# A change to a kernel

A Trainium2 kernel in Tile. Each change is traced through the code before it is run; then its result is given, and at the end why.

## The inputs

From the reference program:

~~~python
kernel_name = 'mk_xattn_seq_d2_seqx_r2_c9be3d'
~~~

The reference program's inputs, by name, type and shape:

~~~text
x: float32 [8, 100, 512]
ctx_1024: float32 [8, 722, 512]
L0_xattn_wq: float32 [512, 512]
L0_xattn_bq: float32 [512]
L0_xattn_wk: float32 [512, 512]
L0_xattn_bk: float32 [512]
L0_xattn_wv: float32 [512, 512]
L0_xattn_bv: float32 [512]
L0_xattn_wo: float32 [512, 512]
L0_xattn_bo: float32 [512]
L0_xattn_ln1_g: float32 [512]
L0_xattn_ln1_b: float32 [512]
L0_xattn_ln2_g: float32 [512]
L0_xattn_ln2_b: float32 [512]
L0_xattn_w1: float32 [512, 2048]
L0_xattn_b1: float32 [2048]
L0_xattn_w2: float32 [2048, 512]
L0_xattn_b2: float32 [512]
L1_xattn_Wq: float32 [512, 1024]
L1_xattn_Wk: float32 [512, 1024]
L1_xattn_Wv: float32 [512, 1024]
L1_xattn_Wfc: float32 [1024, 512]
L1_xattn_gamma: float32 [512]
L1_xattn_beta: float32 [512]
~~~

## The kernel

This version passes the check below. Parts that the changes do not touch are left out, as marked.

~~~python
from contextlib import ExitStack
import concourse.bass as bass
import concourse.tile as tile
from concourse import mybir
from concourse._compat import with_exitstack
from concourse.masks import make_identity
F32 = mybir.dt.float32
F16 = mybir.dt.float16
I32 = mybir.dt.int32
AF = mybir.ActivationFunctionType
ALU = mybir.AluOpType
AX = mybir.AxisListType
B, SQ, SK, E, FF = 8, 100, 722, 512, 2048
KC = E // 128
HALF = SK // 2
NCH = 6
ROWS = [128, 128, 128, 128, 128, SK - 640]
SQP = 112
TERMS = ((0, 0), (0, 1), (1, 0))
GROUPS = ((0, 6), (6, 11), (11, 16))
MS = 2.0 ** 15
@with_exitstack
# ... lines 23 to 26 left out
):
    nc = tc.nc
    const = ctx.enter_context(tc.tile_pool(name="const", bufs=1))
    pool = ctx.enter_context(tc.tile_pool(name="work", bufs=2))
    setup = ExitStack()
    sp = setup.enter_context(tc.tile_pool(name="setup", bufs=1))
    dram = ctx.enter_context(tc.tile_pool(name="scratch", bufs=1, space=bass.MemoryType.DRAM))
    ps_s = ctx.enter_context(tc.tile_pool(name="ps_s", bufs=2, space=bass.MemoryType.PSUM))
    ps_o = ctx.enter_context(tc.tile_pool(name="ps_o", bufs=1, space=bass.MemoryType.PSUM))
    ps_m = ctx.enter_context(tc.tile_pool(name="ps_m", bufs=1, space=bass.MemoryType.PSUM))
    ps_p = ctx.enter_context(tc.tile_pool(name="ps_p", bufs=2, space=bass.MemoryType.PSUM))
    ones = const.tile([128, 128], F32, name="ones")
    nc.vector.memset(ones, 1.0)
    ident = const.tile([128, 128], F32, name="ident")
    make_identity(nc, ident)
    ident16 = const.tile([128, 128], F16, name="ident16")
    nc.vector.tensor_copy(ident16, ident)
    mvt = [const.tile([128, NCH, 2], F32, name=f"mv_{i}") for i in range(2)]
    for t in mvt:
        nc.vector.memset(t, 0.0)
    STG = [const.tile([128, 768], F32, name=f"stage_{i}") for i in range(3)]
    P16 = [t.bitcast(F16).rearrange("p (t k) -> p t k", t=2)[:SQP] for t in STG]
    PT = [const.tile([128, 12, 128], F16, name=f"pt_{i}") for i in range(4)]
    P32 = [const.tile([128, SK], F32, name=f"p32_{i}") for i in range(2)]
    KSR = [const.tile([128, 4, 768], F16, name=f"ks_{i}") for i in range(4)]
    HL = [const.tile([128, 2 * E], F16, name=f"hl_{i}") for i in range(3)]
    for t in HL:
        nc.vector.memset(t[64:128], 0.0)
    WRES = {n: const.tile([128, 2, KC, E], F16, name=f"wres_{i}") for i, n in enumerate(("k", "v", "q", ("v", 0)))}
    WRES["k", 0], WRES["v", 1], WRES["k", 1] = WRES["q"], WRES["v"], WRES["k"]
    NM = [const.tile([SQ, 98], F16, name=f"nm_{i}") for i in range(2)]
    def clear_padding0():
        for t in NM:
            nc.gpsimd.memset(t, 0.0)
        for t in PT:
            nc.gpsimd.memset(t[:, :, SQ:128], 0.0)
        for t in KSR:
            nc.sync.dma_start(out=t[96:98].rearrange("p a b -> p (a b)"), in_=MSD)
            nc.gpsimd.memset(t[:, :, SK:], 0.0)
    def clear_padding1():
        for t in P16:
            nc.gpsimd.memset(t[96:SQP], 0.0)
            nc.gpsimd.memset(t[:, :, SK:768], 0.0)
    counters = {}
    def ring(name, tiles):
        i = counters.get(name, 0)
        counters[name] = i + 1
        return tiles[i % len(tiles)]
    def cols(ap, n, name, q=None):
        t = const.tile([128, n], F32, name=name)
        (q or nc.scalar).dma_start(out=t, in_=ap.rearrange("(c p) -> p c", p=128))
        return t
# ... lines 79 to 82 left out
    def psum(shape=(128, 512)):
        return ps_p.tile(list(shape), F32, tag="pp", name="pp")
    def psum_misc():
        return ps_m.tile([128, 512], F32, tag="pm", name="pm")
    def small(n=1, dt=F32, tag="sm"):
        return pool.tile([128, n], dt, tag=f"{tag}{n}", name=f"{tag}{n}", bufs=4)
    def pow2(s, inv, u, k, n):
        t = small(n, I32, "pa")
        nc.vector.tensor_single_scalar(t, u.bitcast(I32), 23, ALU.logical_shift_right)
        t2 = small(n, I32, "pb")
        nc.vector.tensor_scalar(t2, t, 1, None, ALU.add)
        nc.vector.tensor_single_scalar(t, t2, 1, ALU.logical_shift_right)
        nc.vector.tensor_scalar(t2, t, -1, 205 - k, ALU.mult, ALU.add)
        nc.vector.tensor_single_scalar(s.bitcast(I32), t2, 23, ALU.logical_shift_left)
        if inv is not None:
            nc.vector.tensor_scalar(t, t2, -1, 254, ALU.mult, ALU.add)
            nc.vector.tensor_single_scalar(inv.bitcast(I32), t, 23, ALU.logical_shift_left)
    def rsqrt(v, eps, n, p=128, scale=1.0):
        a = small(n, tag="ra")
        nc.vector.tensor_scalar(a[:p], v, eps, None, ALU.add)
# ... lines 103 to 118 left out
    def colsum(src, n, p=128):
        ps = psum_misc()
        nc.tensor.matmul(out=ps[:, :n], lhsT=ones[:p, :], rhs=src, start=True, stop=True)
        return ps[:, :n]
    def split(hi, lo, src, on_act=False):
        if on_act:
            nc.scalar.copy(hi, src)
        else:
            nc.vector.tensor_copy(hi, src)
        nc.gpsimd.tensor_tensor(lo, src, hi, ALU.subtract)
    XS = 4.0
    SC = const.tile([128, 2, 33], F32, name="SC")
    IO, I1, I2, IQ, IK, IV, IF = 0, 1, 9, 17, 21, 25, 29
    def weighted_rows(raw, c, acc=None):
        acc = acc or nat()[:, : raw.shape[2]]
        nc.vector.tensor_scalar(acc, raw[:, 0, :], c[:, 0:1], None, ALU.mult)
        for kc in range(1, KC):
            nc.vector.scalar_tensor_tensor(acc, raw[:, kc, :], c[:, kc : kc + 1], acc, ALU.mult, ALU.add)
        return acc
    def bias_cols(dst, raw, bcol, add):
        n = raw.shape[2] // 128
        if n == 4:
            ps = ps_o.tile([128, 512], F32, tag="O", name="bo")
# ... lines 142 to 153 left out
    sig0 = const.tile([128, 1], F32, name="sig0")
    inv0 = const.tile([128, 3], F32, name="inv0")
    raw0, bias0, w0, bscaled, scale0 = {}, {}, {}, {}, {}
    def load0(name, w):
        raw0[name] = sp.tile([128, KC, E], F32, tag="raw", name=f"raw_{name}", bufs=3)
        nc.sync.dma_start(out=raw0[name], in_=w.rearrange("(c p) n -> p c n", p=128))
    def bias_of(name, bc):
        bb = const.tile([128, KC], F32, name=f"bias_{name}")
        bias_cols(bb, raw0[name], b1lc, bc)
        bias0[name] = bb
        if name != "v":
            bscaled[name] = const.tile([128, KC], F32, name=f"bs_{name}")
            nc.vector.tensor_scalar(bscaled[name], bb, scale0[name], None, ALU.mult)
    gb = const.tile([128, KC], F32, name="gb")
    gm = const.tile([128, KC], F32, name="gm")
# ... lines 169 to 171 left out
    nc.vector.tensor_tensor(gm, gm, b1lc, ALU.max)
    nc.vector.tensor_tensor(gb, gb, gm, ALU.add)
    def weight0(i, name, bc=None):
        r = raw0[name]
        u = small(8, tag="u0")
        w = WRES[name]
        for kc in range(KC):
            nc.scalar.activation(w[:, 0, kc, :], r[:, kc, :], AF.Square, scale=gb[:, kc : kc + 1], accum_out=u[:, kc : kc + 1])
        nc.vector.tensor_tensor(u[:, KC:], bc, bc, ALU.mult)
        us = small(2, tag="us")
        nc.vector.tensor_reduce(us, colsum(u, 8).rearrange("p (a c) -> p a c", c=KC), AX.X, ALU.add)
        ut = small(1, tag="ut")
        nc.vector.scalar_tensor_tensor(ut, us[:, 0:1], float(E), us[:, 1:2], ALU.mult, ALU.add)
        nc.vector.tensor_scalar(ut, ut, 3.0, None, ALU.mult)
        s = const.tile([128, 1], F32, name=f"s_{name}")
        pow2(s, inv0[:, i : i + 1], ut, 0, 1)
        gs = small(4, tag="gs")
        nc.vector.tensor_scalar(gs, g1c, s, 1.0 / XS, ALU.mult, ALU.mult)
        for kc in range(KC):
            if name != "v":
                split_piece(w[:, 0, kc, :], w[:, 1, kc, :], r[:, kc, :], gs[:, kc : kc + 1])
            else:
                nc.scalar.activation(r[:, kc, :], r[:, kc, :], AF.Copy, scale=gs[:, kc : kc + 1])
                split(w[:, 0, kc, :], w[:, 1, kc, :], r[:, kc, :], True)
        w0[name] = w
        scale0[name] = s
    def split_piece(dst_hi, dst_lo, raw, s):
        nc.scalar.activation(dst_hi, raw, AF.Copy, scale=s)
        nc.vector.scalar_tensor_tensor(dst_lo, raw, s, dst_hi, ALU.mult, ALU.subtract)
    QD0 = dram.tile([E, 2, B * SQ], F16, name="QD0")
    QD1 = dram.tile([2 * E, 2, B * SQ], F16, name="QD1")
    WOS = dram.tile([KC, 128, 2, E], F16, name="WOS")
    MSD = dram.tile([2, 3072], F16, name="MSD")
    W1S = dram.tile([FF // 128, 128, KC, 2, 128], F16, name="W1S")
    W2S = dram.tile([FF // 128, 128, 2, E], F16, name="W2S")
    WQS = dram.tile([8, 128, KC, 2, 128], F16, name="WQS")
    WFS = dram.tile([8, 128, 2, E], F16, name="WFS")
    X1 = dram.tile([B, SQ, E], F32, name="X1")
    X2 = dram.tile([B, SQ, E], F32, name="X2")
    def nat():
        return pool.tile([128, E], F32, tag="nat", name="nat", bufs=4)
    def hlt():
        return ring("hl", HL)
    def xs():
        return more.tile([SQ, E], F32, tag="xs", name="xs", bufs=4)
    def wst():
        return more.tile([128, 1024], F16, tag="wst", name="wst", bufs=4)
    def brow(row):
        t = xs()
        nc.sync.dma_start(out=t, in_=row.partition_broadcast(SQ))
        return t
    ucol = const.tile([128, B], F32, name="ucol")
    ctxT = {}
    def prep0(b):
        def group(g):
            if g == 0:
                ctxT[0, b] = pool.tile([128, 8, 736], F16, tag="ctxT", name="ctxT")
            T = ctxT[0, b]
            mv = mvt[b % 2]
            ts = []
            for c in range(3 * g, 3 * g + 3):
                n = ROWS[c]
                t = nat()
                nc.sync.dma_start(out=t[:n], in_=cx[b, c * 128 : c * 128 + n, :])
# ... lines 236 to 253 left out
    def prep_first(xT0):
        T = ctxT[0, 0] = pool.tile([128, 8, 736], F16, tag="ctxT", name="ctxT")
        mv = sp.tile([128, 8, 2], F32, name="mv8")
        nc.vector.memset(mv, 0.0)
        src = [cx[0, c * 128 : c * 128 + ROWS[c], :] for c in range(NCH)] + [x[0], x[1]]
        to = [T[:, :, c * 128 : c * 128 + (ROWS[c] + 15) // 16 * 16] for c in range(NCH)]
# ... lines 260 to 272 left out
        for c, t in enumerate(ts):
# ... lines 274 to 278 left out
            eng.tensor_tensor(h[:n, E:], t[:n], h[:n, :E], ALU.subtract)
            nc.sync.dma_start_transpose(to[c], h[: to[c].shape[2]])
        m2 = small(6, tag="m2")
        nc.vector.tensor_tensor(m2, mv[:, :NCH, 0], mv[:, :NCH, 0], ALU.mult)
        nc.vector.tensor_tensor(m2, m2, mv[:, :NCH, 1], ALU.add)
        nc.vector.tensor_reduce(ucol[:, 0:1], m2, AX.X, ALU.max)
    sc1 = const.tile([128, B], F32, name="sc1")
    isc1 = const.tile([128, B], F32, name="isc1")
    def ctx_scales():
        ps = colsum(ucol, B)
        u = small(B)
        nc.vector.tensor_scalar(u, ps, float(E), None, ALU.mult)
        pow2(sc1, isc1, u, 8, B)
    def prep1(b):
        def chunk(c):
            if c == 0:
                ctxT[1, b] = pool.tile([128, 8, 736], F16, tag="ctxT", name="ctxT")
            T = ctxT[1, b]
            n = ROWS[c]
            t = nat()
            nc.sync.dma_start(out=t[:n], in_=cx[b, c * 128 : c * 128 + n, :])
            h = hlt()
            s = sc1[:n, b : b + 1]
            nc.scalar.activation(h[:n, :E], t[:n], AF.Copy, scale=s)
            nc.vector.scalar_tensor_tensor(h[:n, E:], t[:n], s, h[:n, :E], ALU.mult, ALU.subtract)
            m = (n + 15) // 16 * 16
            nc.sync.dma_start_transpose(T[:, :, c * 128 : c * 128 + m], h[:m])
        return [(0.7, lambda c=c: chunk(c)) for c in range(NCH)]
    Vt, KSt, QSt = {}, {}, {}
    def unit_of(u):
        return (0, u, 0) if u < B else (1, (u - B) // 2, (u - B) % 2)
    w1res = {}
    def proj_v(u):
        L, b, hf = unit_of(u)
        def chunk(c):
            if c == 0:
                Vt[u] = pool.tile([128, NCH, 1056], F16, tag="V", name="V")
                if L == 0:
                    nc.gpsimd.memset(Vt[u].rearrange("p c (h e) -> p c h e", e=66)[:, :, :, 64:65], 1.0)
            hd = 32 if L == 0 else 64
            if L == 0:
                V = Vt[u].rearrange("p c (h e) -> p c h e", e=66)
                hi, lo = V[:, :, :, 32:64], V[:, :, :, 0:32]
            else:
                V = Vt[u][:, :, :1024].rearrange("p c (h t d) -> p c h t d", t=2, d=hd)
                hi, lo = V[:, :, :, 0, :], V[:, :, :, 1, :]
            w = w0["v"] if L == 0 else w1res["v", hf]
            T = ctxT[L, b]
            n = ROWS[c]
            ps = psum()
            for i, (a, w_) in enumerate(TERMS):
                for kc in range(KC):
                    nc.tensor.matmul(
                        out=ps[:n], lhsT=T[:, a * KC + kc, c * 128 : c * 128 + n], rhs=w[:, w_, kc, :],
                        start=(i == 0 and kc == 0), stop=(i == 2 and kc == KC - 1))
            pv = ps[:n].rearrange("p (h d) -> p h d", d=hd)
            nc.scalar.copy(hi[:n, c], pv)
            nc.vector.tensor_tensor(lo[:n, c], pv, hi[:n, c], ALU.subtract)
        return [(2.6, lambda c=c: chunk(c)) for c in range(NCH)]
    def load_q(u, oc=None):
        L, b, hf = unit_of(u)
        if L == 0:
            if u not in QSt:
                QSt[u] = pool.tile([128, 16, SQ], F16, tag="QS", name="QS")
            q = QSt[u]
            src = QD0.rearrange("(g d) t k -> d g t k", d=32)
            hs = slice(0, 16) if oc is None else slice(4 * oc, 4 * oc + 4)
            for r, t in enumerate((0, 0, 1)):
                nc.sync.dma_start(out=q[32 * r : 32 * r + 32, hs], in_=src[:, hs, t, b * SQ : (b + 1) * SQ])
        else:
            q = pool.tile([128, 16, SQ], F16, tag="QS", name="QS").rearrange("p (t h) q -> p t h q", t=2)
            src = QD1.rearrange("(g d) t k -> d g t k", d=64)
            for r in range(2):
                for t in range(2):
                    nc.sync.dma_start(
                        out=q[64 * r : 64 * r + 64, t],
                        in_=src[:, 8 * hf : 8 * hf + 8, t, b * SQ : (b + 1) * SQ])
            QSt[u] = q
    def proj_k(u):
        L, b, hf = unit_of(u)
        kn = {}
        def piece(oc, j):
            w = w0["k"] if L == 0 else w1res["k", hf]
            T = ctxT[L, b]
            if j == 0:
                kn[oc] = pool.tile([128, 2, SK], F16, tag="KN", name="KN", bufs=2)
            K = kn[oc]
            ps = psum()
            sl = slice(j * HALF, (j + 1) * HALF)
            for i, (a, w_) in enumerate(TERMS):
                for kc in range(KC):
                    nc.tensor.matmul(
                        out=ps[:, :HALF], lhsT=w[:, w_, kc, oc * 128 : (oc + 1) * 128], rhs=T[:, a * KC + kc, sl],
                        start=(i == 0 and kc == 0), stop=(i == 2 and kc == KC - 1))
            if L == 0:
                bias = bscaled["k"][:, oc : oc + 1]
                nc.scalar.activation(K[:, 0, sl], ps[:, :HALF], AF.Identity, bias=bias)
                nc.vector.scalar_tensor_tensor(K[:, 1, sl], ps[:, :HALF], bias, K[:, 0, sl], ALU.add, ALU.subtract)
            else:
                nc.scalar.copy(K[:, 0, sl], ps[:, :HALF])
                nc.vector.tensor_tensor(K[:, 1, sl], ps[:, :HALF], K[:, 0, sl], ALU.subtract)
            if j == 1:
                stack(oc)
        def stack(oc):
            K = kn[oc]
            if L == 0:
                KSt[u, oc] = KS = ring("ks", KSR)
                KD = dram.tile([128, 2, SK], F16, tag="KD", name="KD", bufs=4)
                nc.sync.dma_start(out=KD, in_=K)
                src = KD.rearrange("(h d) t k -> d h t k", d=32)
                for r in range(3):
                    nc.sync.dma_start(out=KS[32 * r : 32 * r + 32, :, :SK], in_=src[:, :, r % 2, :])
            else:
                if oc % 2 == 0:
                    KSt[u, oc // 2] = ring("ks", KSR)
                KS = KSt[u, oc // 2]
                for j in range(2):
                    for t in range(2):
                        nc.sync.dma_start(
                            out=KS[64 * t : 64 * t + 64, 2 * (oc % 2) + j, :SK], in_=K[64 * j : 64 * j + 64, t, :])
            if u == 0:
                load_q(u, oc)
            elif oc == 3:
                load_q(u)
        return [(2.0, lambda oc=oc, j=j: piece(oc, j)) for oc in range(4) for j in range(2)]
    sums, Ot, On = {}, {}, {}
    fo = const.tile([128, 2, 8], F32, name="fo")
    sig1 = const.tile([128, 4, B], F32, name="sig1")
    def scores(u, h):
        L, b, hf = unit_of(u)
        S = ps_s.tile([128, 2, 512], F32, tag="S", name="S")
        KS, q = KSt[u, h // 4], QSt[u]
        for j in range(2):
            sl = slice(j * HALF, (j + 1) * HALF)
            if L == 0:
                nc.tensor.matmul(
                    out=S[:SQ, j, :HALF], lhsT=q[:96, h, :], rhs=KS[:96, h % 4, sl], start=True, stop=True)
            else:
                for t in range(2):
                    nc.tensor.matmul(
                        out=S[:SQ, j, :HALF], lhsT=q[:, t, h, :], rhs=KS[:, h % 4, sl], start=(t == 0), stop=(t == 1))
        nm = small(1, tag="nm")
        nc.vector.tensor_reduce(nm[:SQ], S[:SQ, :, :HALF], AX.XY, ALU.max, negate=True)
        return S, nm
    def negated(nm):
        nz = ring("nm", NM)
        nc.vector.tensor_scalar(nz[:, 96:97], nm[:SQ], 1.0 / MS, None, ALU.mult)
        nc.vector.scalar_tensor_tensor(nz[:, 97:98], nm[:SQ], 1.0 / MS, nz[:, 96:97], ALU.mult, ALU.subtract)
        return nz
    def front0(u, h, nz):
        KS, q = KSt[u, h // 4], QSt[u]
        T = ps_s.tile([128, 2, 512], F32, tag="S", name="ST")
        nc.tensor.matmul(out=T[:98, 0, 400 : 400 + SQ], lhsT=nz, rhs=ident16[:SQ, :SQ], start=True, stop=True)
        nc.scalar.copy(q[96:98, h, :], T[96:98, 0, 400 : 400 + SQ])
        for c in range(NCH):
            nc.tensor.matmul(
                out=T[:, c // 3, (c % 3) * SQ : (c % 3) * SQ + SQ], lhsT=KS[:98, h % 4, c * 128 : c * 128 + 128],
                rhs=q[:98, h, :], start=True, stop=True)
        P = ring("p32", P32)[:, : 6 * SQ].rearrange("p (c q) -> p c q", q=SQ)
        nc.scalar.activation(
            P.rearrange("p (a c) q -> p a (c q)", a=2), T[:, :, : 3 * SQ], AF.Exp, scale=sig0)
        pt = ring("pt", PT)
        nc.scalar.copy(pt[:, 0:6, :SQ], P)
        nc.gpsimd.tensor_tensor(pt[:, 6:12, :SQ], P, pt[:, 0:6, :SQ], ALU.subtract)
        return pt
    def front1(u, h, S, nm):
        L, b, hf = unit_of(u)
        if h == 0:
            sums[u] = pool.tile([128, 8], F32, tag="sums", name="sums", bufs=3)
        sg = sig1[:SQ, 2 * hf + h // 4, b : b + 1]
        nb = small(1, tag="nb")
        nc.vector.tensor_tensor(nb[:SQ], nm[:SQ], sg, ALU.mult)
        P = ring("p32", P32)[:SQ]
        nc.scalar.activation(
            P.rearrange("p (a k) -> p a k", a=2), S[:SQ, :, :HALF], AF.Exp, bias=nb[:SQ], scale=sg,
            accum_out=sums[u][:SQ, h : h + 1])
        p16 = ring("p16", P16)
        if h % 2 == 0:
            nc.vector.tensor_copy(p16[:SQ, 0, :SK], P)
        else:
            nc.scalar.copy(p16[:SQ, 0, :SK], P)
        nc.gpsimd.tensor_tensor(p16[:SQ, 1, :SK], P, p16[:SQ, 0, :SK], ALU.subtract)
        pt = ring("pt", PT)
        nc.sync.dma_start_transpose(pt[:, :, 0:SQP], p16.rearrange("p t k -> p (t k)"))
        return pt
    def head_back(u, h, pt):
        L, b, hf = unit_of(u)
        g, (h0, h1) = [(g, r) for g, r in enumerate(GROUPS if L == 0 else ((0, 8),)) if r[0] <= h < r[1]][0]
        if h == h0:
            Ot[u, g] = ps_o.tile([128, 512], F32, tag="O", name="O")
        O = Ot[u, g]
        j = h - h0
        if L == 0:
            V = Vt[u].rearrange("p c (h e) -> p c h e", e=66)
            for c in range(NCH):
                n = ROWS[c]
                nc.tensor.matmul(
                    out=O[:, j * 65 : j * 65 + 65], lhsT=pt[:n, c, :], rhs=V[:n, c, h, 0:65],
                    start=(c == 0), stop=False)
                nc.tensor.matmul(
                    out=O[:, j * 65 + 32 : j * 65 + 65], lhsT=pt[:n, 6 + c, :], rhs=V[:n, c, h, 32:65],
                    start=False, stop=(c == NCH - 1))
        else:
            V = Vt[u][:, :, :1024].rearrange("p c (h t d) -> p c h t d", t=2, d=64)
            for c in range(NCH):
                n = ROWS[c]
                for i, (a, t) in enumerate(TERMS):
                    nc.tensor.matmul(
                        out=O[:, j * 64 : j * 64 + 64], lhsT=pt[:n, 6 * a + c, :], rhs=V[:n, c, h, t, :],
                        start=(c == 0 and i == 0), stop=(c == NCH - 1 and i == 2))
        if h == h1 - 1:
            finish_o(u, g, h0, h1)
    def finish_o(u, g, h0, h1):
        L, b, hf = unit_of(u)
        rc = small(8, tag="rc")
        if g == 0:
            On[u] = pool.tile([SQ, E], F32, tag="On", name="On", bufs=1)
        if L == 0:
            n = h1 - h0
            O = Ot[u, g][:SQ, : n * 65].rearrange("p (h e) -> p h e", e=65)
            nc.vector.reciprocal(rc[:SQ, :n], O[:, :, 64])
            o = On[u][:, h0 * 32 : h1 * 32].rearrange("p (h d) -> p h d", d=32)
            nc.vector.tensor_reduce(o, O[:, :, 0:64].rearrange("p h (t d) -> p h d t", t=2), AX.X, ALU.add)
            nc.vector.tensor_tensor(o, o, rc[:SQ, :n].unsqueeze(2).to_broadcast([SQ, n, 32]), ALU.mult)
        else:
            nc.vector.reciprocal(rc[:SQ], sums[u][:SQ])
            nc.vector.tensor_tensor(rc[:SQ], rc[:SQ], fo[:SQ, hf], ALU.mult)
            nc.vector.tensor_tensor(
                On[u].rearrange("p (h d) -> p h d", d=64), Ot[u, g][:SQ].rearrange("p (h d) -> p h d", d=64),
                rc[:SQ].unsqueeze(2).to_broadcast([SQ, 8, 64]), ALU.mult)
    def to_T(src, dst, s=None):
        o = hlt()[:SQP]
        if s is None:
            split(o[:SQ, :E], o[:SQ, E:], src)
        else:
            nc.vector.tensor_scalar(o[:SQ, :E], src, s, None, ALU.mult)
            nc.vector.scalar_tensor_tensor(o[:SQ, E:], src, s, o[:SQ, :E], ALU.mult, ALU.subtract)
        nc.sync.dma_start_transpose(dst, o)
    OTt = {}
    def o_transposed(u):
        OTt[u] = more.tile([128, 8, SQP], F16, tag="OT", name="OT", bufs=2)
        to_T(On[u], OTt[u])
    def project_out(u_list, scr):
        ps = psum()
        n = KC * len(u_list)
        for k in range(n):
            w = wst().rearrange("p (t n) -> p t n", t=2)
            nc.sync.dma_start(out=w, in_=scr[k])
            OT = OTt[u_list[k // KC]]
            for i, (a, w_) in enumerate(TERMS):
                nc.tensor.matmul(
                    out=ps[:SQ], lhsT=OT[:, a * KC + k % KC, :SQ], rhs=w[:, w_, :],
                    start=(k == 0 and i == 0), stop=(k == n - 1 and i == 2))
        return ps
    boB = const.tile([SQ, E], F32, name="boB")
    invo = const.tile([128, 1], F32, name="invo")
    yT, hT, acc, x2T = {}, {}, {}, {}
    def mean_rs(src, eps, scale=1.0):
        st = small(6, tag="st")
        nc.vector.bn_stats(st[:SQ], src)
        mv = small(2, tag="mv")
        nc.vector.bn_aggr(mv[:SQ], st[:SQ])
        return mv, rsqrt(mv[:SQ, 1:2], eps, 1, SQ, scale)
    def post0(b):
        def fn():
            xb = xs()
            nc.sync.dma_start(out=xb, in_=x[b])
            nc.gpsimd.tensor_tensor(xb, xb, boB, ALU.add)
            ps = project_out([b], WOS)
            x1 = xs()
            nc.vector.scalar_tensor_tensor(x1, ps[:SQ], invo[:SQ], xb, ALU.mult, ALU.add)
            nc.sync.dma_start(out=X1[b], in_=x1)
        return [(0.1, lambda: o_transposed(b)), (2.0, lambda: None), (2.8, fn)]
    b1p = const.tile([128, FF // 128], F32, name="b1p")
    inv1 = const.tile([128, 8], F32, name="inv1")
    shb = const.tile([128, 8], F32, name="shb")
    ish = const.tile([128, 1], F32, name="ish")
    inv2 = const.tile([128, 1], F32, name="inv2")
    invf = const.tile([128, 1], F32, name="invf")
    def pairT(t, i):
        return t[:, i, :].rearrange("p (b q) -> p b q", b=2)[:, :, :SQ]
    def ffn(p):
        def norm(j):
            b = 2 * p + j
            acc[b] = a0 = xs()
            nc.sync.dma_start(out=a0, in_=X1[b])
            mv, rs = mean_rs(a0, 1e-5, XS)
            y = xs()
            nc.vector.tensor_scalar(y, a0, mv[:SQ, 0:1], rs[:SQ], ALU.subtract, ALU.mult)
            if j == 0:
                yT[p] = more.tile([128, 8, 2 * SQP], F16, tag="yT", name="yT", bufs=1)
            to_T(y, yT[p][:, :, j * SQP : (j + 1) * SQP])
            nc.gpsimd.tensor_tensor(a0, a0, brow(b2), ALU.add)
        hp = {}
        def up(f):
            if f % 4 == 0:
                hp[0] = more.tile([128, 4, 2 * SQ], F32, tag="h", name="h", bufs=1)
# ... lines 576 to 585 left out
        def act(k):
            h = hp[0]
            nc.scalar.activation(h, h, AF.Gelu)
            hT[p] = more.tile([128, 4, 2, 2 * SQ], F16, tag="hT", name="hT", bufs=1)
            for g in range(2):
                sl = slice(2 * g, 2 * g + 2)
                s = shb[:, 2 * k + g : 2 * k + g + 1]
                hi, lo = hT[p][:, sl, 0, :], hT[p][:, sl, 1, :]
                nc.vector.tensor_scalar(hi, h[:, sl, :], s, None, ALU.mult)
                nc.vector.scalar_tensor_tensor(lo, h[:, sl, :], s, hi, ALU.mult, ALU.subtract)
# ... lines 596 to 610 left out
        def residual(b, j):
# ... lines 612 to 623 left out
            if j == 0:
                x2T[p] = more.tile([128, 8, 2 * SQP], F16, tag="yT", name="x2T", bufs=1)
            to_T(x2, x2T[p][:, :, j * SQP : (j + 1) * SQP], s[:SQ])
        def query(oc):
# ... lines 628 to 635 left out
            qn = more.tile([128, 2, 2 * SQ], F16, tag="QN", name="QN")
# ... lines 637 to 662 left out
    usum = const.tile([128, 8], F32, name="usum")
    def block(w, kind, i, col, g=None, extra=None, scr=None, dst=None):
        st = {}
        def load():
            if kind == "rows":
                st["raw"] = more.tile([128, 2, E], F32, tag="big", name="raw", bufs=2)
                src = w[i * 256 : (i + 1) * 256, :]
            else:
                st["raw"] = more.tile([128, KC, 256], F32, tag="big", name="raw", bufs=2)
                src = w[:, i * 256 : (i + 1) * 256]
            nc.sync.dma_start(out=st["raw"], in_=src.rearrange("(c p) n -> p c n", p=128))
        def norm():
            raw = st["raw"]
            st["u"] = u = small(4, tag="ub")
            if dst is not None:
                if i % 2 == 0:
                    w1res[dst] = WRES[dst]
                st["o"] = w1res[dst][:, :, :, (i % 2) * 256 : (i % 2) * 256 + 256]
                to = [st["o"][:, 0, kc, :] for kc in range(KC)]
            else:
                st["o"] = more.tile([128, 2, 1024], F16, tag="big", name="whl", bufs=2)
                to = [st["o"][:, kc // 2, (kc % 2) * 256 : (kc % 2) * 256 + 256] for kc in range(KC)]
            if g is None and dst is None:
                nc.scalar.activation(
                    st["o"][:, 0, :], raw.rearrange("p c n -> p (c n)"), AF.Square, accum_out=u[:, 0:1])
            else:
                for kc in range(KC):
                    sc = {} if g is None else dict(scale=g[:, kc : kc + 1])
                    nc.scalar.activation(to[kc], raw[:, kc, :], AF.Square, accum_out=u[:, kc : kc + 1], **sc)
        def scale():
            n = 1 if g is None and dst is None else KC
            ut = small(1, tag="ut")
            nc.vector.tensor_reduce(ut, colsum(st["u"][:, :n], n), AX.X, ALU.add)
            pow2(SC[:, 0, col : col + 1], SC[:, 1, col : col + 1], ut, 7, 1)
            if extra is not None:
                extra(st["raw"], ut)
            s = SC[:, 0, col : col + 1]
            if g is None:
                st["s"] = [s] * KC
            else:
                gs = small(4, tag="gs")
                nc.vector.tensor_scalar(gs, g, s, None, ALU.mult)
                st["s"] = [gs[:, kc : kc + 1] for kc in range(KC)]
        def piece(k):
            raw, o = st["raw"], st["o"]
            if kind == "rows":
                v = o.rearrange("p c (t n) -> p c t n", t=2)
                split_piece(v[:, k, 0, :], v[:, k, 1, :], raw[:, k, :], st["s"][k])
                return
            for kc in (2 * k, 2 * k + 1):
                if dst is not None:
                    split_piece(o[:, 0, kc, :], o[:, 1, kc, :], raw[:, kc, :], st["s"][kc])
                else:
                    v = o.rearrange("p f (c t n) -> p f c t n", c=KC, t=2)
                    split_piece(v[:, :, kc, 0, :], v[:, :, kc, 1, :],
                                raw[:, kc, :].rearrange("p (f n) -> p f n", n=128), st["s"][kc])
        def save():
            at = scr[2 * i : 2 * i + 2]
            nc.sync.dma_start(
                out=at.rearrange("f p a b -> p f (a b)") if kind == "rows"
                else at.rearrange("f p a b c -> p f (a b c)"), in_=st["o"])
        l = [(0.8, load), (0.8, norm), (0.4, scale)] + [(0.7, lambda k=k: piece(k)) for k in range(2)]
        return l + ([] if dst is not None else [(0.4, save)])
    def wo_block():
        raw = raw0["o"]
        junk = sp.tile([128, E], F16, name="junk")
        u = small(4, tag="ub")
        for kc in range(KC):
            nc.scalar.activation(junk, raw[:, kc, :], AF.Square, accum_out=u[:, kc : kc + 1])
        ut = small(1, tag="ut")
        nc.vector.tensor_reduce(ut, colsum(u, KC), AX.X, ALU.add)
        pow2(SC[:, 0, IO : IO + 1], SC[:, 1, IO : IO + 1], ut, 7, 1)
        nc.vector.tensor_tensor(invo, SC[:, 1, IO : IO + 1], inv0[:, 2:3], ALU.mult)
        a = weighted_rows(raw, bias0["v"], sp.tile([128, E], F32, name="acc"))
        ps = psum_misc()
        nc.tensor.matmul(out=ps[:SQ], lhsT=ones[:, :SQ], rhs=a, start=True, stop=True)
        t = sp.tile([128, E], F32, name="bo")
        nc.sync.dma_start(out=t[:SQ], in_=bo.partition_broadcast(SQ))
        nc.vector.tensor_tensor(boB, ps[:SQ], t[:SQ], ALU.add)
        for kc in range(KC):
            h = hlt()
            split_piece(h[:, :E], h[:, E:], raw[:, kc, :], SC[:, 0, IO : IO + 1])
            nc.sync.dma_start(out=WOS[kc], in_=h.rearrange("p (t n) -> p t n", t=2))
    def jobs_w1():
        def one(c):
            def extra(raw, ut):
                nc.vector.tensor_copy(usum[:, c : c + 1], ut)
                bias_cols(b1p[:, 2 * c : 2 * c + 2], raw, b2lc, b1c[:, 2 * c : 2 * c + 2])
            return block(w1, "cols", c, I1 + c, g=g2c, extra=extra, scr=W1S)
        def scales():
            nc.vector.tensor_scalar(inv1, SC[:, 1, I1 : I1 + 8], 1.0 / XS, None, ALU.mult)
            bb = small(16, tag="bsq")
            nc.vector.tensor_tensor(bb, b1p, b1p, ALU.mult)
            ub = small(1, tag="u")
            nc.vector.tensor_reduce(ub, colsum(bb, 16), AX.X, ALU.add)
            u = small(1, tag="ut")
            nc.vector.tensor_reduce(u, usum, AX.X, ALU.add)
            uh = small(1, tag="uh")
            nc.vector.scalar_tensor_tensor(uh, u, float(E), ub, ALU.mult, ALU.add)
            nc.vector.tensor_scalar(uh, uh, 2.0, None, ALU.mult)
            pow2(shb[:, 0:1], ish, uh, 0, 1)
        return sum((one(c) for c in range(8)), []) + [(0.3, scales)]
    def jobs_w2():
        def scales():
            m = small(1, tag="sx")
            nc.vector.tensor_reduce(m, SC[:, 0, I2 : I2 + 8], AX.X, ALU.min)
            nc.vector.tensor_tensor(m, m, shb[:, 0:1], ALU.mult)
            nc.vector.tensor_scalar(shb, SC[:, 1, I2 : I2 + 8], m, None, ALU.mult)
            nc.vector.tensor_reduce(m, SC[:, 1, I2 : I2 + 8], AX.X, ALU.max)
            nc.vector.tensor_tensor(inv2, m, ish, ALU.mult)
        return sum((block(w2, "rows", r, I2 + r, scr=W2S) for r in range(8)), []) + [(0.3, scales)]
    def jobs_wq1():
        return sum((block(Wq, "cols", c, IQ + c, scr=WQS) for c in range(4)), [])
    def jobs_wfc():
        def scales():
            s, i = small(4, tag="sf"), small(4, tag="if")
            m = small(1, tag="sx")
            nc.vector.tensor_tensor(s, SC[:, 0, IV : IV + 4], SC[:, 0, IF : IF + 4], ALU.mult)
            nc.vector.tensor_tensor(i, SC[:, 1, IV : IV + 4], SC[:, 1, IF : IF + 4], ALU.mult)
            nc.vector.tensor_reduce(m, s, AX.X, ALU.min)
            nc.vector.tensor_reduce(invf, i, AX.X, ALU.max)
            nc.vector.tensor_scalar(i, i, m, None, ALU.mult)
            nc.vector.tensor_copy(
                fo.rearrange("p a (c d) -> p (a c) d", d=4), i.unsqueeze(2).to_broadcast([128, 4, 4]))
        return sum((block(Wfc, "rows", r, IF + r, scr=WFS) for r in range(4)), []) + [(0.3, scales)]
    def jobs_kv(hf):
        l = []
        for n, w, col in (("v", Wv, IV), ("k", Wk, IK)):
            for i in (2 * hf, 2 * hf + 1):
                l += block(w, "cols", i, col + i, dst=(n, hf))
        return l
    def sig1_finish(b):
        def fn():
            sg = sig1[:, :, b]
            nc.vector.tensor_scalar(sg, sg, isc1[:, b : b + 1], None, ALU.mult)
            nc.vector.tensor_tensor(sg, sg, SC[:, 1, IK : IK + 4], ALU.mult)
        return [(0.1, fn)]
    xT = {}
    def queries0_in(p, j, dst=None):
        if j == 0:
            xT[p] = dst or more.tile([128, 8, 2 * SQP], F16, tag="yT", name="xT", bufs=1)
        t = nat()[:SQ]
        nc.sync.dma_start(out=t, in_=x[2 * p + j])
        mv, rs = mean_rs(t, 1e-5, XS)
        nc.vector.tensor_scalar(t, t, mv[:SQ, 0:1], rs[:SQ], ALU.subtract, ALU.mult)
        to_T(t, xT[p][:, :, j * SQP : (j + 1) * SQP])
    def queries0(p, oc, pl=None):
        ps = psum()
        for i, (a, w_) in enumerate(TERMS):
# ... lines 812 to 817 left out
        qn = (pl or more).tile([128, 2, 2 * SQ], F16, tag="QN", name="QN", bufs=2)
        nc.scalar.activation(qn[:, 0], ps[:, : 2 * SQ], AF.Identity, bias=bias)
        nc.vector.scalar_tensor_tensor(qn[:, 1], ps[:, : 2 * SQ], bias, qn[:, 0], ALU.add, ALU.subtract)
        nc.sync.dma_start(out=QD0[oc * 128 : (oc + 1) * 128, :, 2 * p * SQ : (2 * p + 2) * SQ], in_=qn)
    def queries0_all(p):
        return ([(0.5, lambda j=j: queries0_in(p, j)) for j in range(2)],
                [(1.0, lambda oc=oc: queries0(p, oc)) for oc in range(4)])
    def merge(lists):
        items = []
        for li, (lo, l) in enumerate(lists):
            tot = sum(c for c, _ in l) or 1.0
            a = 0.0
            for c, f in l:
                items.append((lo + (1.0 - lo) * a / tot, li, lo, c, f))
                a += c
        items.sort(key=lambda t: (t[0], t[1]))
        return [(lo, c, f) for _, _, lo, c, f in items]
    def run(l):
        for _, f in l:
            f()
    mst = sp.tile([128, 48], F16, name="mst")
    nc.gpsimd.memset(mst, MS)
    nc.gpsimd.dma_start(out=MSD.rearrange("a (b c) -> (a b) c", c=48), in_=mst)
    xT0 = sp.tile([128, 8, 2 * SQP], F16, name="xT0")
    xT[0] = xT0
    prep_first(xT0)
    load0("q", wq)
    load0("v", wv)
    bvc = cols(bv, KC, "bvc", nc.sync)
    weight0(1, "k", bkc)
    bias_of("k", bkc)
    v0, k0 = proj_v(0), proj_k(0)
    run(k0[:1])
    weight0(0, "q", bqc)
    bias_of("q", bqc)
    nc.vector.tensor_tensor(sig0, inv0[:, 0:1], inv0[:, 1:2], ALU.mult)
    nc.vector.tensor_scalar(sig0, sig0, 32.0 ** -0.5, None, ALU.mult)
    clear_padding0()
    queries0(0, 0, sp)
    run(k0[1:2])
    bias_of("v", bvc)
    weight0(2, "v", bvc)
# ... lines 860 to 863 left out
    b1c = cols(b1, FF // 128, "b1c", nc.sync)
    first = {0: v0[:2], 1: v0[2:4], 2: v0[4:]}
    for oc in range(1, 4):
        first[3 * oc - 3] = first.get(3 * oc - 3, []) + [
            (1.0, lambda oc=oc: queries0(0, oc, sp))] + k0[2 * oc : 2 * oc + 2]
    more = None
    def open_more():
        nonlocal more
        setup.close()
        more = ctx.enter_context(tc.tile_pool(name="more", bufs=2, reuse_waits="tile"))
    NU = 3 * B
    fill = {u: [] for u in range(NU)}
    start = {}
    def after(u, frac, l):
        start[u, len(fill[u])] = frac
        fill[u].append(l)
    for u in range(NU):
        if u + 1 < NU:
            fill[u].append(proj_v(u + 1) + proj_k(u + 1))
        if u < 3:
            qi, qo = queries0_all(u + 1)
            after(u, 0.6, qi)
            after(u + 1, 0.1, qo)
        if u + 2 < B:
            fill[u].append(prep0(u + 2))
        elif u + 2 < NU and (u + 2 - B) % 2 == 0:
            pre = [(0.3, ctx_scales)] if u + 2 == B else []
            fill[u].append(pre + prep1((u + 2 - B) // 2))
    def after_heads(u, l):
        after(u, 0.4 if u >= B else 0.25, l)
    for b in range(B):
        after_heads(b + 1, post0(b))
        after_heads(B + 2 * b + 1, [(0.1, lambda b=b: o_transposed(B + 2 * b))])
        if b < B - 1:
            after_heads(B + 2 * b + 2, [(0.1, lambda b=b: o_transposed(B + 2 * b + 1))] + post1(b))
    side = {u: [] for u in range(NU)}
    w1j, w2j = jobs_w1(), jobs_w2()
    def spread(l, lo, hi):
        n = hi - lo
        for i in range(n):
            side[lo + i] += l[len(l) * i // n : len(l) * (i + 1) // n]
    spread(w1j + w2j + jobs_wq1() + jobs_kv(0), 1, 7)
    side[7] += jobs_kv(1)
    side[8] += jobs_wfc()
    for p, (a, e) in enumerate(((5, 8), (8, 12), (12, 16), (16, 20))):
        fs = ffn(p)
        k = e - a
        cut = [len(fs) * i // k for i in range(k + 1)]
        for i in range(k):
            side[a + i] += fs[cut[i] : cut[i + 1]]
        side[e - 1] += sig1_finish(2 * p) + sig1_finish(2 * p + 1)
    def lowered(c, f):
        def g():
            with tc.high_priority(offset=-300):
                f()
        return (c, g)
    for u in range(NU):
        after(u, 0.85 if u == 0 else 0.0, [lowered(c, f) for c, f in side[u]] if u < 4 else side[u])
    LAG = 2
    stages = []
    pending = []
    def step(u=None, h=None):
        with tc.high_priority(offset=80):
            new = None
            if u is not None:
                S, nm = scores(u, h)
                new = (u, h, S, negated(nm) if u < B else nm)
            if stages:
                v, g, S_, nm_ = stages.pop(0)
                pending.append((v, g, front0(v, g, nm_) if v < B else front1(v, g, S_, nm_)))
            if new:
                stages.append(new)
    for u in range(NU):
        nh = 16 if u < B else 8
        fl = merge([(start.get((u, i), 0.0), f) for i, f in enumerate(fill[u])])
        tot = sum(c for _, c, _ in fl) or 1.0
        done, k = 0.0, 0
        for h in range(nh):
            step(u, h)
            if u < B and h == nh - 1:
                step()
            if u == 6 and h == 0:
                clear_padding1()
            if u == 0 and h < 9:
                run(first.get(h, []))
                if h == 4:
                    wo_block()
                if h == 8:
                    open_more()
            while k < len(fl) and done < tot * (h + 1) / nh and fl[k][0] * nh < h + 1:
                done += fl[k][1]
                fl[k][2]()
                k += 1
                if len(pending) > LAG:
                    head_back(*pending.pop(0))
            if len(pending) > LAG:
                head_back(*pending.pop(0))
        run([t[1:] for t in fl[k:]])
    step()
    while pending:
        head_back(*pending.pop(0))
    o_transposed(NU - 1)
    run(post1(B - 1))
_INS = ['x', 'ctx_1024', 'L0_xattn_wq', 'L0_xattn_bq', 'L0_xattn_wk', 'L0_xattn_bk', 'L0_xattn_wv', 'L0_xattn_bv',
# ... lines 968 to 970 left out
TC_KW = dict(schedule_with_timeline_sim=True)
_OUTS = [((8, 100, 512), 'float32')]
def kernel(**inputs):
# ... lines 974 to 980 left out
    for name in _INS:
        a = _np.ascontiguousarray(inputs[name])
        arrays[f"in_{name}_dram"] = a
        args.append(nc.dram_tensor(f"in_{name}_dram", a.shape, _mybir.dt.from_np(a.dtype), kind="ExternalInput").ap())
    for i, (shape, dtype) in enumerate(_OUTS):
        dt = _mybir.dt.from_np(_np.dtype(dtype))
        args.append(nc.dram_tensor(f"out_{i}_dram", shape, dt, kind="ExternalOutput").ap())
# ... lines 988 to 993 left out
~~~

## The check

Each version is built for the chip and then run in the instruction-level simulator with its race detector on. The run must end, and the outputs must be finite and agree with the reference within bounds. A version can fail by a data race, a semaphore race, a deadlock, NaN or inf, wrong values, a read of memory that it has not written, or a refusal by the build. The simulator fills memory that was never written with NaN and refuses most reads of bytes that still belong to an earlier tile. Tile gives a tile its slot at its first write; tiles of one tag take their slots in the order in which the code first writes them, while other ready work may be reordered; a deadlock over slots is found when the kernel is built.

## Change 1, to the kernel above

~~~diff
--- before.py
+++ after.py
@@ -308,33 +308,63 @@
     def unit_of(u):
         return (0, u, 0) if u < B else (1, (u - B) // 2, (u - B) % 2)
     w1res = {}
-    def proj_v(u):
+    def v_tile(u, s):
+        V = Vt[u, s] = pool.tile([128, NCH, 528], F16, tag="V", name="V", bufs=4)
+        if u < B:
+            nc.gpsimd.memset(V.rearrange("p c (h e) -> p c h e", e=66)[:, :, :, 64:65], 1.0)
+    def v_split(u, s):
+        if u < B:
+            V = Vt[u, s].rearrange("p c (h e) -> p c h e", e=66)
+            return V[:, :, :, 32:64], V[:, :, :, 0:32]
+        V = Vt[u, s][:, :, :512].rearrange("p c (h t d) -> p c h t d", t=2, d=64)
+        return V[:, :, :, 0, :], V[:, :, :, 1, :]
+    def proj_v0(u):
+        T, w = ctxT, w0
+        def pair(s, c):
+            if c == 0:
+                v_tile(u, s)
+            hi, lo = v_split(u, s)
+            ps = psum()
+            for j in range(2):
+                n = ROWS[c + j]
+                for i, (a, w_) in enumerate(TERMS):
+                    for kc in range(KC):
+                        nc.tensor.matmul(
+                            out=ps[:n, j * 256 : j * 256 + 256],
+                            lhsT=T[0, u][:, a * KC + kc, (c + j) * 128 : (c + j) * 128 + n],
+                            rhs=w["v"][:, w_, kc, s * 256 : s * 256 + 256],
+                            start=(i == 0 and kc == 0), stop=(i == 2 and kc == KC - 1))
+            for n, sl in ((128, slice(0, 2)),) if c < 4 else ((128, slice(0, 1)), (ROWS[5], slice(1, 2))):
+                pv = ps.rearrange("p (c h d) -> p c h d", c=2, d=32)[:n, sl]
+                to = slice(c + sl.start, c + sl.stop)
+                nc.scalar.copy(hi[:n, to], pv)
+                nc.vector.tensor_tensor(lo[:n, to], pv, hi[:n, to], ALU.subtract)
+        return [[(2.6, lambda s=s, c=c: pair(s, c)) for c in (0, 2, 4)] for s in range(2)]
+    def proj_v1(u):
         L, b, hf = unit_of(u)
         def chunk(c):
             if c == 0:
-                Vt[u] = pool.tile([128, NCH, 1056], F16, tag="V", name="V")
-                if L == 0:
-                    nc.gpsimd.memset(Vt[u].rearrange("p c (h e) -> p c h e", e=66)[:, :, :, 64:65], 1.0)
-            hd = 32 if L == 0 else 64
-            if L == 0:
-                V = Vt[u].rearrange("p c (h e) -> p c h e", e=66)
-                hi, lo = V[:, :, :, 32:64], V[:, :, :, 0:32]
-            else:
-                V = Vt[u][:, :, :1024].rearrange("p c (h t d) -> p c h t d", t=2, d=hd)
-                hi, lo = V[:, :, :, 0, :], V[:, :, :, 1, :]
-            w = w0["v"] if L == 0 else w1res["v", hf]
-            T = ctxT[L, b]
-            n = ROWS[c]
+                v_tile(u, 0)
+                v_tile(u, 1)
+            w, T, n = w1res["v", hf], ctxT[L, b], ROWS[c]
             ps = psum()
             for i, (a, w_) in enumerate(TERMS):
                 for kc in range(KC):
                     nc.tensor.matmul(
                         out=ps[:n], lhsT=T[:, a * KC + kc, c * 128 : c * 128 + n], rhs=w[:, w_, kc, :],
                         start=(i == 0 and kc == 0), stop=(i == 2 and kc == KC - 1))
-            pv = ps[:n].rearrange("p (h d) -> p h d", d=hd)
-            nc.scalar.copy(hi[:n, c], pv)
-            nc.vector.tensor_tensor(lo[:n, c], pv, hi[:n, c], ALU.subtract)
+            for s in range(2):
+                hi, lo = v_split(u, s)
+                pv = ps[:n, s * 256 : s * 256 + 256].rearrange("p (h d) -> p h d", d=64)
+                nc.scalar.copy(hi[:n, c], pv)
+                nc.vector.tensor_tensor(lo[:n, c], pv, hi[:n, c], ALU.subtract)
         return [(2.6, lambda c=c: chunk(c)) for c in range(NCH)]
+    def proj(u):
+        k = proj_k(u)
+        if u < B:
+            va, vb = proj_v0(u)
+            return va + k[:4] + vb + k[4:]
+        return proj_v1(u) + k
     def load_q(u, oc=None):
         L, b, hf = unit_of(u)
         if L == 0:
@@ -469,22 +499,22 @@
         O = Ot[u, g]
         j = h - h0
         if L == 0:
-            V = Vt[u].rearrange("p c (h e) -> p c h e", e=66)
+            V = Vt[u, h // 8].rearrange("p c (h e) -> p c h e", e=66)
             for c in range(NCH):
                 n = ROWS[c]
                 nc.tensor.matmul(
-                    out=O[:, j * 65 : j * 65 + 65], lhsT=pt[:n, c, :], rhs=V[:n, c, h, 0:65],
+                    out=O[:, j * 65 : j * 65 + 65], lhsT=pt[:n, c, :], rhs=V[:n, c, h % 8, 0:65],
                     start=(c == 0), stop=False)
                 nc.tensor.matmul(
-                    out=O[:, j * 65 + 32 : j * 65 + 65], lhsT=pt[:n, 6 + c, :], rhs=V[:n, c, h, 32:65],
+                    out=O[:, j * 65 + 32 : j * 65 + 65], lhsT=pt[:n, 6 + c, :], rhs=V[:n, c, h % 8, 32:65],
                     start=False, stop=(c == NCH - 1))
         else:
-            V = Vt[u][:, :, :1024].rearrange("p c (h t d) -> p c h t d", t=2, d=64)
+            V = Vt[u, h // 4][:, :, :512].rearrange("p c (h t d) -> p c h t d", t=2, d=64)
             for c in range(NCH):
                 n = ROWS[c]
                 for i, (a, t) in enumerate(TERMS):
                     nc.tensor.matmul(
-                        out=O[:, j * 64 : j * 64 + 64], lhsT=pt[:n, 6 * a + c, :], rhs=V[:n, c, h, t, :],
+                        out=O[:, j * 64 : j * 64 + 64], lhsT=pt[:n, 6 * a + c, :], rhs=V[:n, c, h % 4, t, :],
                         start=(c == 0 and i == 0), stop=(c == NCH - 1 and i == 2))
         if h == h1 - 1:
             finish_o(u, g, h0, h1)
@@ -846,7 +876,7 @@
     bvc = cols(bv, KC, "bvc", nc.sync)
     weight0(1, "k", bkc)
     bias_of("k", bkc)
-    v0, k0 = proj_v(0), proj_k(0)
+    v0, k0 = sum(proj_v0(0), []), proj_k(0)
     run(k0[:1])
     weight0(0, "q", bqc)
     bias_of("q", bqc)
@@ -879,7 +909,7 @@
         fill[u].append(l)
     for u in range(NU):
         if u + 1 < NU:
-            fill[u].append(proj_v(u + 1) + proj_k(u + 1))
+            fill[u].append(proj(u + 1))
         if u < 3:
             qi, qo = queries0_all(u + 1)
             after(u, 0.6, qi)
~~~

### Trace

1. The diff, hunk by hunk.
- Hunk 1: `proj_v` is replaced by `v_tile`, `v_split`, `proj_v0`, `proj_v1`, `proj`. Tag "V" goes from [128, 6, 1056] F16 with 2 slots to [128, 6, 528] with `bufs=4`, keyed `Vt[u, s]`. `proj_v0` packs two chunks into one "pp" PSUM tile.
- Hunk 2: `head_back` reads `Vt[u, h // 8]`, `h % 8` (layer 0) and `Vt[u, h // 4]`, `h % 4` (layer 1).
- Hunk 3: `v0` becomes the six `pair` jobs of unit 0.
- Hunk 4: `fill[u]` gets `proj(u + 1)`, ordered `va + k[:4] + vb + k[4:]` for layer 0.

2. Space. Old: 2 × 6 × 1056 × 2 = 25344 bytes per partition. New: 4 × 6 × 528 × 2 = 25344, with 6336 a multiple of 32. PSUM tags are untouched.

3. Shapes in `pair`. 528 = 8 × 66, so `hi` is [128, 6, 8, 32]. `pv` is 512 = 2 × h × 32, h = 8. `hi[:n, to]` for c=0 is [128, 2, 8, 32], matching `pv`. For c=4: chunk 4 with 128 rows from columns 0:256, chunk 5 with `ROWS[5]` = 82 rows from columns 256:512, exactly what the j=1 matmuls write. `lhsT` columns for chunk 5 are 640:722, within 736. Weight columns s·256.. are heads 8s..8s+7 of width 32, so head 11 is `Vt[u, 1]` index 3, columns 352:384 = 11 × 32. The mapping agrees.

4. Do two groups in one bank spoil each other? The Trainium skill, "PSUM — Partial Sum Buffer", says a first matmul clears the written-bits of the whole bank but leaves the data, and that only groups open at once conflict. Group j=0 issues all 12 matmuls before j=1's `start`, and matmuls complete in program order on TensorE. Nothing accumulates into columns 0:256 afterwards; the copies read intact data. ScalarE copy then VectorE subtract are chained through `hi`, and the subtract has one PSUM input. For c=4 the second copy and the first subtract share the bank; Tile serialises same-bank pairs of two engines within one tile.

5. `proj_v1`. 512 = h × 2 × 64, h = 4; `pv` is [n, 4, 64]. Head 6 is `Vt[u, 1]` index 2, PSUM columns 384:448 = 6 × 64. First writes go s=0 then s=1, the order of the `v_tile` calls. Columns 512:528 are never read. In layer 0 column 64 is memset per tile and column 65 is outside `0:65`.

6. Unit 0: is V written before `head_back` reads it? `first[0]`, `[1]`, `[2]` now hold (s0,c0),(s0,c2) / (s0,c4),(s1,c0) / (s1,c2),(s1,c4). `pending` grows by one from h=1, reaching 3 at h=3, after all six ran. Chunks 0 to 5 of `ctxT[0, 0]` are needed earlier, but `prep_first` wrote them all. `w0["v"]` is looked up when `pair` runs, after `weight0(2, "v", bvc)`. Lines 860 to 863 and the tail of `group` are left out.

7. V slots. Allocation order is (u,0),(u,1),(u+1,0),(u+1,1); (u+1,0) needs (u-1,0) released, (u+1,1) needs (u-1,1). After unit u-1's extra `step()` and one pop, `pending` holds heads 13, 14, 15, all in `Vt[u-1, 1]`. So `va` is free at once, and `vb` comes several jobs later, after those pops (step(u,1) makes 4 pending; h=1, 2, 3 drain them). This is looser than before. For unit 8's V, in unit 7, both tiles are taken at chunk 0, the same point as the old single tile and against the same releases of unit 6.

8. The new order also moves `proj_k`. `ring("ks", KSR)` has four const tiles with no slot rotation; dependencies follow program order. `stack(oc)` for unit u+1 takes ring index 4(u+1)+oc, the same tile as `KSt[u, oc]`. That tile is read by `scores(u, h)` and `front0(u, h)` for h // 4 = oc; `front0(u, g)` is issued in step g+1. So `stack(0)` must be issued at h ≥ 4, `stack(1)` at h ≥ 8, `stack(2)` at h ≥ 12, `stack(3)` at h = 15 (extra step). Is any now issued early? An early one would silently give unit u the keys of u+1.

9. Positions in the list of total 15.6 + 16 = 31.6. Old fractions for the j=1 pieces: 17.6, 21.6, 25.6, 29.6 → 0.557, 0.684, 0.810, 0.937. New: `va` 0–7.8, k0 7.8, k1 9.8, k2 11.8, k3 13.8, `vb` 15.8–23.6, k5 25.6, k7 29.6. So `stack(0)` at 0.310, `stack(1)` at 0.437; the last two are unchanged. An item runs at the first h with `done < tot * (h + 1) / nh`, `done` being the cost of all items sorted ahead; an item at the head of the queue with `fl[k][0] * nh >= h + 1` also blocks.

10. Unit 0. Lists: proj (31.6), `qi` from 0.6 (1.0), `prep0(2)` (costs left out, call p), side empty at 0.85. tot = 32.6 + p. Ahead of k3: 13.8 plus prep0 items with fraction below 0.437. With small p, 13.8/32.6 × 16 = 6.8, so it runs when h + 1 > 6.8, h = 6. For h ≥ 8 it would need done/tot ≥ 0.5. With `group(g)` covering three chunks of six, there are two groups; if equal, only the first, p/2, lies ahead, and (13.8 + p/2)/(32.6 + p) < 0.5 for every p. So `stack(1)` is issued at h = 6 (h = 7 only if the ratio passes 0.4375). k1: with small p, 9.8/32.6 × 16 = 4.8, h = 4 or later, after step(4) issued `front0(0, 3)`: safe.

11. Was the old k5, k7 timing consistent with this model? k5: (25.6 + `qi`)/32.6 ≈ 0.82 → 13 > 12; old k3: 0.68 → h = 10 or 11. The passing code meets step 8's bounds, so the model holds.

12. Consequence. At h = 6, after step(6), `stack(1)` DMAs unit 1's keys into `KSR[1]`, rows 0:96. `KSt[0, 1]` is that tile. Still to be issued: `front0(0, 6)`, `scores(0, 7)`, `front0(0, 7)`. Tile orders them after the DMA as readers, so no race exists. Later units have lists spread over similar fractions, so done/tot near 0.44 gives h = 6 or 7; at h = 7 `front0(u, 7)` alone still follows.

13. Finite or not? Head 7 at h = 6: `scores` and `front0` both use the wrong keys: consistent max, finite, wrong. Head 6: `scores(0, 6)` took the max from the right keys, `front0(0, 6)` recomputes with batch 1's keys. `Exp` of sig0 × (s' − max): P may exceed 1, and `pt` is F16, overflowing above about e^11; the F16 row sum could vanish if all terms fall far below. Both batches pass the same layer norm and weights, so their maxima over 722 keys are similar for moderate logits; the input scale is not printed. The elaborate hi/lo splitting hints at large logits, which leaves inf possible.

14. Weighing. Steps 2 to 7 close. The early overwrite of `KSR[1]` is fixed by program order on every schedule: heads 6 and 7 attend with the next batch's keys. Wrong finite values rank first; F16 overflow to inf from the mismatched max ranks second. The forecast is a failure by wrong values.

Verdict before the run: it gives wrong values (chance of passing: 6 in 100).

### Result

The version produced NaN or inf.

~~~text
NonfiniteError: the PE array's copy of I-1576's weights has 71 nonfinite elements, 0.433349609375%
~~~

## Trying a fix

Step 12 found the early overwrite, and step 13 the overflow. The 71 elements at 0.433349609375% mean 16384 weights, a 128 by 128 operand; I-1576 likely loads `pt`. The `proj` order must put every `stack` back at its old position, still deferring `vb`.

~~~diff
--- before.py
+++ after.py
@@ -364,5 +364,5 @@
         if u < B:
             va, vb = proj_v0(u)
-            return va + k[:4] + vb + k[4:]
+            return va + k[:1] + vb + k[1:]
         return proj_v1(u) + k
     def load_q(u, oc=None):
~~~

The j=1 pieces start at 17.6, 21.6, 25.6 and 29.6 of 31.6 again, as in the passing kernel. Unit 1's `stack(0)` also falls after unit 0's `stack(3)` at h=6, so the `ring("ks", KSR)` indices, swapped by the failing order, return to step 8's. `vb` still starts after `va` and one key piece, at h=4 or later. The first KN tile stays open across `vb`; two slots suffice. A hidden fault in the halved V tiles is the remaining risk. Chance of passing: 88 in 100.

The patched version passed the check.

The run confirms that the new order passes the check; not run on a chip. The patch cures the fault. It leaves one key piece, not four, ahead of `vb`. The try's "must put every `stack` back at its old position" is too strong: step 8 bounds only the earliest h, so `stack(1)` needs h ≥ 8, and in unit 0 `stack(0)` must also follow the start-up `stack(3)` at h = 6. `ring("ks", KSR)` is still guarded by job costs alone.

## Why change 1 failed

`ring("ks", KSR)` cycles four const tiles in program order, and no printed line checks that a tile's readers have been issued. This rule comes from the code. Before the change all V jobs stood ahead of the key jobs, and their costs held `stack(1)` back until its last reader, `front0(u, 7)` in step 8, had been issued; the new order lets it run from h = 6.

A chip would read the same wrong keys, since the program itself orders the overwrite first (not run).

The trace in hindsight. Steps 8 to 12 reached the cause, but the ranking failed. Step 13 assumed "their maxima over 722 keys are similar for moderate logits" without a number, while noting that the input scale is not printed. One score exceeding the stale maximum by about 11.09, once scaled, suffices. The check stops at a nonfinite operand on the way, whereas wrong values are judged at the end, so an overflow that is later read as such an operand is what gets reported, and step 14's ranking left that out.

Step 8's "ring index 4(u+1)+oc" is likely false in unit 0 of the failing version. `first[3 * oc - 3]` issues its `stack(3)` at h = 6, likely after unit 1's `stack(0)`, near h = 4 if the left-out `prep0` costs are small. Unit 1's `stack(0)` then takes `KSR[3]`, and unit 1's `stack(3)` later overwrites it before unit 1 reads it. So step 10's "safe" probably missed a second, finite fault (not run alone). `stack(1)` still lands on `KSR[1]`. In the patched version `stack(0)` waits until h = 8 or later (17.6/31.6 × 16 = 8.9) and `stack(1)` until h = 10 or later (21.6/31.6 × 16 = 10.9), which removes both.

Step 7's "step(u,1) makes 4 pending" is also false: the extra pops leave at most 3 there, and head 15 is popped by h = 2. Its allocation order is false at start-up as well: unit 1's first `va` job runs at h = 0, before `first[1]` opens `Vt[0, 1]`, though the four tiles still fill just the four slots. Its conclusion on the V slots stands.

To carry over. When a change reorders jobs that refill a hand-cycled ring of const tiles, count every ring call in issue order, start-up code included, against each tile's last reader. If the overwrite falls between a softmax's maximum and its exponential into F16, ask how far a score can exceed the stale maximum: past about 11.09, once scaled, it becomes inf, and the check stops there before any values are compared.
